# Moving the gate transpose and output-bias steps into the expert loop, with step counters numbered across the whole run

A Trainium2 kernel in raw Bass, reviewed for correctness before it was run.

## The reference

~~~python
import numpy as np
import jax
import jax.numpy as jnp
def _softmax(x, axis=-1):
    return jax.nn.softmax(x, axis=axis)
def _gelu(x):
    return jax.nn.gelu(x, approximate=True)
def _silu(x):
    return jax.nn.silu(x)
def _sigmoid(x):
    return jax.nn.sigmoid(x)
def _layernorm(x, axis=-1, eps=1e-05):
    m = jnp.mean(x, axis=axis, keepdims=True)
    v = jnp.var(x, axis=axis, keepdims=True)
    return (x - m) / jnp.sqrt(v + eps)
def _scatter_add(tgt, idx, src, axis=0):
    return tgt.at[idx].add(src)
def _segment_sum(src, seg, n):
    return jax.ops.segment_sum(src, seg, n)
kernel_name = 'mk_decoder_postln_d2_seqx_r8_db3805'
def setup_inputs(seed: int=0):
    np.random.seed(seed)
    _w = jnp.asarray
    def _rec_inputs():
        import jax
        import jax.numpy as jnp
        _rk = jax.random.key(seed)
        x = -0.0005207 + 1.001 * jax.random.normal(jax.random.fold_in(_rk, 1), (64, 64, 128), jnp.float32)
        _lenS = 64 - jax.random.randint(jax.random.fold_in(_rk, 7), (64,), 0, max(1, 64 // 4) + 1, jnp.int32)
        _lenS2 = 64 - jax.random.randint(jax.random.fold_in(_rk, 8), (64,), 0, max(1, 64 // 4) + 1, jnp.int32)
        _ctx_512P = jax.random.normal(jax.random.fold_in(_rk, 11), (64, 16, 64), jnp.float32)
        _ctx_512c = jax.random.dirichlet(jax.random.fold_in(_rk, 511), 0.3 * jnp.ones((16,), jnp.float32), (64, 64))
        _ctx_512t = jnp.einsum('bsk,bkd->bsd', _ctx_512c, _ctx_512P)
        _ctx_512t = _ctx_512t * jax.lax.rsqrt(jnp.mean(jnp.square(_ctx_512t)) + 1e-12) * 0.953939
        ctx_512 = 0.502058 + 0.29099 * (_ctx_512t + 0.3 * jax.random.normal(jax.random.fold_in(_rk, 611), (64, 64, 64), jnp.float32))
        itok_BxS2xS_0_7 = jax.random.randint(jax.random.fold_in(_rk, 12), (64, 64, 64), 0, 8, jnp.int32)
        return (x, ctx_512, itok_BxS2xS_0_7)
    x, ctx_512, itok_BxS2xS_0_7 = _rec_inputs()
    def _L0_attn_setup():
        import jax, jax.numpy as jnp
        import numpy as np
        D = 128
        H = 16
        key = jax.random.key(seed)
        ks = jax.random.split(key, 5)
        x = jax.random.normal(ks[0], (2, 256, D), dtype=jnp.float32)
        s = 0.02
        W_attn = jax.random.normal(ks[1], (D, 3 * D), dtype=jnp.float32) * s
        b_attn = jnp.zeros((3 * D,), dtype=jnp.float32)
        W_proj = jax.random.normal(ks[2], (D, D), dtype=jnp.float32) * s
        b_proj = jnp.zeros((D,), dtype=jnp.float32)
        return {'x': x, 'W_attn': W_attn, 'b_attn': b_attn, 'W_proj': W_proj, 'b_proj': b_proj}
    _L0_attn_all = _L0_attn_setup()
    _L0_attn_in = {k: v for k, v in _L0_attn_all.items() if k in ('W_attn', 'b_attn', 'W_proj', 'b_proj')}
    del _L0_attn_all
    def _L0_xattn_setup():
        import jax, jax.numpy as jnp
        import numpy as np
        key = jax.random.key(seed)
        k1, k2, k3, k4, k5 = jax.random.split(key, 5)
        B, K, S, E, I, D = (4, 2, 64, 8, 128, 256)
        x = jax.random.normal(k1, (B, S, I), dtype=jnp.float32)
        weights = jax.random.uniform(k2, (B, K, S), dtype=jnp.float32)
        ensembles = jax.random.randint(k3, (B, K, S), 0, E, dtype=jnp.int64)
        lim1 = float(np.sqrt(6.0 / (D + I)))
        proj_in = jax.random.uniform(k4, (E, D, I), dtype=jnp.float32, minval=-lim1, maxval=lim1)
        proj_out = jax.random.uniform(k5, (E, I, D), dtype=jnp.float32, minval=-lim1, maxval=lim1)
        return {'x': x, 'weights': weights, 'ensembles': ensembles, 'proj_in': proj_in, 'proj_out': proj_out}
    _L0_xattn_all = _L0_xattn_setup()
    _L0_xattn_in = {k: v for k, v in _L0_xattn_all.items() if k in ('proj_in', 'proj_out')}
    del _L0_xattn_all
    def _L0_ffn_setup():
        import jax, jax.numpy as jnp
        import numpy as np
        D_MODEL = 128
        N_EXPERTS = 8
        TOP_K = 2
        key = jax.random.key(seed)
        ks = jax.random.split(key, 8)
        d, e = (D_MODEL, N_EXPERTS)
        s = 1.0 / np.sqrt(d)
        return {'x': jax.random.normal(ks[0], (4, 256, d), dtype=jnp.float32), 'W_gate': jax.random.uniform(ks[1], (d, e), jnp.float32, -s, s), 'b_gate': jax.random.uniform(ks[2], (e,), jnp.float32, -s, s), 'W1': jax.random.uniform(ks[3], (e, d, d), jnp.float32, -s, s), 'b1': jax.random.uniform(ks[4], (e, d), jnp.float32, -s, s), 'W2': jax.random.uniform(ks[5], (e, d, d), jnp.float32, -s, s), 'b2': jax.random.uniform(ks[6], (e, d), jnp.float32, -s, s)}
    _L0_ffn_all = _L0_ffn_setup()
    _L0_ffn_in = {k: v for k, v in _L0_ffn_all.items() if k in ('W_gate', 'b_gate', 'W1', 'b1', 'W2', 'b2')}
    del _L0_ffn_all
    def _L1_attn_setup():
        import jax, jax.numpy as jnp
        import numpy as np
        key = jax.random.key(seed)
        x = jax.random.normal(key, (8, 512, 128), dtype=jnp.float32)
        return {'x': x}
    _L1_attn_all = _L1_attn_setup()
    _L1_attn_in = {k: v for k, v in _L1_attn_all.items() if k in ()}
    del _L1_attn_all
    def _L1_xattn_setup():
        import jax, jax.numpy as jnp
        import numpy as np
        B, LQ, LK = (8, 256, 256)
        QD, KD, VD = (128, 64, 64)
        key = jax.random.key(seed)
        ks = jax.random.split(key, 9)
        s = 0.02
        return {'query': jax.random.normal(ks[0], (B, LQ, QD), jnp.float32), 'key': jax.random.normal(ks[1], (B, LK, KD), jnp.float32), 'value': jax.random.normal(ks[2], (B, LK, VD), jnp.float32), 'Wq': jax.random.normal(ks[3], (QD, QD), jnp.float32) * s, 'bq': jnp.zeros((QD,), jnp.float32), 'Wk': jax.random.normal(ks[4], (KD, QD), jnp.float32) * s, 'bk': jnp.zeros((QD,), jnp.float32), 'Wv': jax.random.normal(ks[5], (VD, QD), jnp.float32) * s, 'bv': jnp.zeros((QD,), jnp.float32)}
    _L1_xattn_all = _L1_xattn_setup()
    _L1_xattn_in = {k: v for k, v in _L1_xattn_all.items() if k in ('Wq', 'bq', 'Wk', 'bk', 'Wv', 'bv')}
    del _L1_xattn_all
    def _L1_ffn_setup():
        import jax, jax.numpy as jnp
        import numpy as np
        N_EMBD = 128
        NUM_EXPERTS = 8
        TOP_K = 2
        D_FF = 4 * N_EMBD
        B, S = (4, 256)
        key = jax.random.key(seed)
        ks = jax.random.split(key, 7)
        scale = lambda fan_in: 1.0 / np.sqrt(fan_in)
        x = jax.random.normal(ks[0], (B, S, N_EMBD), dtype=jnp.float32)
        W_router = jax.random.normal(ks[1], (N_EMBD, NUM_EXPERTS), dtype=jnp.float32) * scale(N_EMBD)
        b_router = jnp.zeros((NUM_EXPERTS,), dtype=jnp.float32)
        W1 = jax.random.normal(ks[2], (NUM_EXPERTS, N_EMBD, D_FF), dtype=jnp.float32) * scale(N_EMBD)
        b1 = jnp.zeros((NUM_EXPERTS, D_FF), dtype=jnp.float32)
        W2 = jax.random.normal(ks[3], (NUM_EXPERTS, D_FF, N_EMBD), dtype=jnp.float32) * scale(D_FF)
        b2 = jnpp = jnp.zeros((NUM_EXPERTS, N_EMBD), dtype=jnp.float32)
        return {'x': x, 'W_router': W_router, 'b_router': b_router, 'W1': W1, 'b1': b1, 'W2': W2, 'b2': b2}
    _L1_ffn_all = _L1_ffn_setup()
    _L1_ffn_in = {k: v for k, v in _L1_ffn_all.items() if k in ('W_router', 'b_router', 'W1', 'b1', 'W2', 'b2')}
    del _L1_ffn_all
    return {'x': x, 'ctx_512': ctx_512, 'itok_BxS2xS_0_7': itok_BxS2xS_0_7, 'L0_attn_W_attn': _L0_attn_in['W_attn'], 'L0_attn_b_attn': _L0_attn_in['b_attn'], 'L0_attn_W_proj': _L0_attn_in['W_proj'], 'L0_attn_b_proj': _L0_attn_in['b_proj'], 'L0_xattn_proj_in': _L0_xattn_in['proj_in'], 'L0_xattn_proj_out': _L0_xattn_in['proj_out'], 'L0_ffn_W_gate': _L0_ffn_in['W_gate'], 'L0_ffn_b_gate': _L0_ffn_in['b_gate'], 'L0_ffn_W1': _L0_ffn_in['W1'], 'L0_ffn_b1': _L0_ffn_in['b1'], 'L0_ffn_W2': _L0_ffn_in['W2'], 'L0_ffn_b2': _L0_ffn_in['b2'], 'L1_xattn_Wq': _L1_xattn_in['Wq'], 'L1_xattn_bq': _L1_xattn_in['bq'], 'L1_xattn_Wk': _L1_xattn_in['Wk'], 'L1_xattn_bk': _L1_xattn_in['bk'], 'L1_xattn_Wv': _L1_xattn_in['Wv'], 'L1_xattn_bv': _L1_xattn_in['bv'], 'L1_ffn_W_router': _L1_ffn_in['W_router'], 'L1_ffn_b_router': _L1_ffn_in['b_router'], 'L1_ffn_W1': _L1_ffn_in['W1'], 'L1_ffn_b1': _L1_ffn_in['b1'], 'L1_ffn_W2': _L1_ffn_in['W2'], 'L1_ffn_b2': _L1_ffn_in['b2']}
def reference(x, ctx_512, itok_BxS2xS_0_7, L0_attn_W_attn, L0_attn_b_attn, L0_attn_W_proj, L0_attn_b_proj, L0_xattn_proj_in, L0_xattn_proj_out, L0_ffn_W_gate, L0_ffn_b_gate, L0_ffn_W1, L0_ffn_b1, L0_ffn_W2, L0_ffn_b2, L1_xattn_Wq, L1_xattn_bq, L1_xattn_Wk, L1_xattn_bk, L1_xattn_Wv, L1_xattn_bv, L1_ffn_W_router, L1_ffn_b_router, L1_ffn_W1, L1_ffn_b1, L1_ffn_W2, L1_ffn_b2):
    import jax
    import jax.numpy as jnp
    def _L0_attn_ref(x, W_attn, b_attn, W_proj, b_proj):
        import jax, jax.numpy as jnp
        import numpy as np
        D = 128
        H = 16
        B, S, E = x.shape
        hd = E // H
        qkv = x @ W_attn + b_attn
        q, k, v = jnp.split(qkv, 3, axis=-1)
        q = q.reshape(B, S, H, hd).transpose(0, 2, 1, 3)
        k = k.reshape(B, S, H, hd).transpose(0, 2, 1, 3)
        v = v.reshape(B, S, H, hd).transpose(0, 2, 1, 3)
        att = jnp.einsum('bhqd,bhkd->bhqk', q, k) * (1.0 / jnp.sqrt(jnp.float32(hd)))
        causal = jnp.tril(jnp.ones((S, S), dtype=bool))
        att = jnp.where(causal, att, -jnp.inf)
        att = jax.nn.softmax(att, axis=-1)
        y = jnp.einsum('bhqk,bhkd->bhqd', att, v)
        y = y.transpose(0, 2, 1, 3).reshape(B, S, E)
        return y @ W_proj + b_proj
    def _L0_xattn_ref(x, weights, ensembles, proj_in, proj_out):
        import jax, jax.numpy as jnp
        import numpy as np
        E = proj_in.shape[0]
        h = jax.nn.relu(jnp.einsum('edi,bsi->bsed', proj_in, x))
        o = jnp.einsum('eid,bsed->bsei', proj_out, h)
        onehot = jax.nn.one_hot(ensembles, E, dtype=x.dtype)
        gate = jnp.einsum('bks,bkse->bse', weights, onehot)
        return jnp.einsum('bsei,bse->bsi', o, gate)
    def _L0_ffn_ref(x, W_gate, b_gate, W1, b1, W2, b2):
        import jax, jax.numpy as jnp
        import numpy as np
        D_MODEL = 128
        N_EXPERTS = 8
        TOP_K = 2
        B, T, d = x.shape
        xf = x.reshape(-1, d)
        scores = xf @ W_gate + b_gate
        topk_val, topk_idx = jax.lax.top_k(scores, TOP_K)
        onehot = jax.nn.one_hot(topk_idx, N_EXPERTS, dtype=xf.dtype)
        w = jnp.einsum('nk,nke->ne', topk_val, onehot)
        h = jax.nn.relu(jnp.einsum('nd,edh->neh', xf, W1) + b1)
        y = jnp.einsum('neh,ehd->ned', h, W2) + b2
        out = jnp.einsum('ned,ne->nd', y, w)
        return out.reshape(B, T, d)
    def _L1_attn_ref(x):
        import jax, jax.numpy as jnp
        import numpy as np
        B, T, C = x.shape
        tril = jnp.tril(jnp.ones((T, T), dtype=jnp.float32))
        attn = jnp.where(tril == 0, -jnp.inf, jnp.zeros((T, T), dtype=jnp.float32))
        attn = jax.nn.softmax(attn, axis=-1)
        return jnp.einsum('ts,bsc->btc', attn, x)
    def _L1_xattn_ref(query, key, value, Wq, bq, Wk, bk, Wv, bv):
        import jax, jax.numpy as jnp
        import numpy as np
        B, LQ, LK = (8, 256, 256)
        QD, KD, VD = (128, 64, 64)
        q = jnp.einsum('bld,de->ble', query, Wq) + bq
        k = jnp.einsum('bld,de->ble', key, Wk) + bk
        v = jnp.einsum('bld,de->ble', value, Wv) + bv
        scores = jnp.einsum('bqe,bke->bqk', q, k)
        attn = jax.nn.softmax(scores, axis=-1)
        out = jnp.einsum('bqk,bke->bqe', attn, v)
        return out
    def _L1_ffn_ref(x, W_router, b_router, W1, b1, W2, b2):
        import jax, jax.numpy as jnp
        import numpy as np
        N_EMBD = 128
        NUM_EXPERTS = 8
        TOP_K = 2
        D_FF = 4 * N_EMBD
        B, S = (4, 256)
        Bv, Sv, D = x.shape
        flat_x = x.reshape(-1, D)
        T = flat_x.shape[0]
        logits = flat_x @ W_router + b_router
        top_vals, top_idx = jax.lax.top_k(logits, TOP_K)
        neg_inf = jnp.full_like(logits, -jnp.inf)
        sparse_logits = neg_inf.at[jnp.arange(T)[:, None], top_idx].set(top_vals)
        router_weights = jax.nn.softmax(sparse_logits, axis=-1)
        final_output = jnp.zeros_like(flat_x)
        for e in range(NUM_EXPERTS):
            expert_mask = jnp.any(top_idx == e, axis=-1)
            h = jax.nn.relu(flat_x @ W1[e] + b1[e])
            y = h @ W2[e] + b2[e]
            w = router_weights[:, e] * expert_mask.astype(x.dtype)
            final_output = final_output + y * w[:, None]
        return final_output.reshape(Bv, Sv, D)
    x = _layernorm(x + _L0_attn_ref(x, L0_attn_W_attn, L0_attn_b_attn, L0_attn_W_proj, L0_attn_b_proj), axis=-1)
    x = _layernorm(x + _L0_xattn_ref(x, ctx_512, itok_BxS2xS_0_7, L0_xattn_proj_in, L0_xattn_proj_out), axis=-1)
    x = _layernorm(x + _L0_ffn_ref(x, L0_ffn_W_gate, L0_ffn_b_gate, L0_ffn_W1, L0_ffn_b1, L0_ffn_W2, L0_ffn_b2), axis=-1)
    x = _layernorm(x + _L1_attn_ref(x), axis=-1)
    x = _layernorm(x + _L1_xattn_ref(x, ctx_512, ctx_512, L1_xattn_Wq, L1_xattn_bq, L1_xattn_Wk, L1_xattn_bk, L1_xattn_Wv, L1_xattn_bv), axis=-1)
    x = _layernorm(x + _L1_ffn_ref(x, L1_ffn_W_router, L1_ffn_b_router, L1_ffn_W1, L1_ffn_b1, L1_ffn_W2, L1_ffn_b2), axis=-1)
    return x
_drawn_inputs = setup_inputs
def setup_inputs(seed=0):
    import zlib
    import numpy as np
    out = dict(_drawn_inputs(seed))
    spreads = {'L0_attn_b_attn': (0.0, 0.1),
     'L0_attn_b_proj': (0.0, 0.1),
     'L1_xattn_bq': (0.0, 0.8),
     'L1_xattn_bk': (0.0, 0.8),
     'L1_xattn_bv': (0.0, 0.1),
     'L1_ffn_b_router': (0.0, 0.1),
     'L1_ffn_b1': (0.0, 0.1),
     'L1_ffn_b2': (0.0, 0.1)}
    factors = {'L1_xattn_Wq': 5.546, 'L1_xattn_Wk': 4.942}
    for name, (base, spread) in spreads.items():
        noise = np.random.default_rng([zlib.crc32(name.encode()), seed]).standard_normal(out[name].shape)
        drawn = base * np.exp(spread * noise) if base else spread * noise
        out[name] = jnp.asarray(drawn.astype(out[name].dtype))
    for name, factor in factors.items():
        out[name] = (out[name] * factor).astype(out[name].dtype)
    return out
~~~

## The kernel before

This version passed the check below.

Parts that the change does not touch are left out, as marked.

~~~python
from contextlib import ExitStack
import concourse.bass as bass
from concourse import mybir
F32 = mybir.dt.float32
F32R = mybir.dt.float32r
BF16 = mybir.dt.bfloat16
I32 = mybir.dt.int32
U32 = mybir.dt.uint32
ALU = mybir.AluOpType
ACT = mybir.ActivationFunctionType
AX = mybir.AxisListType
P = 128
D = 128
S = 64
TILES = 4
G = TILES * P
SEQS = G // S
STREAMS = 2
H = 16
HD = D // H
PAIRS = H // 2
E = 8
CD = 64
VW = 4 * HD + 2
LIGHT = 4
EPS = 1e-5
LNS = 6
CHUNKS = {2: 2, 3: 1, 6: 4}
ATT_SCALE = float(HD) ** -0.5
CLEARED = 1 + 2 * STREAMS
CONSTS_IN = 32
ACT_SET_UP = 3
ATT_PACK = [("ident", P, P), ("parity", P, 2), ("pair_mask", P, PAIRS), ("vmask", P, D), ("outmask", P, 2),
            ("mean_w", P, P), ("iota", P, E), ("eps", P, 1), ("w_attn", P, 3 * D),
            ("b_attn", P, 3), ("w_proj", P, D), ("b_proj", 1, D), ("w_xk", CD, D), ("b_xk", P, 1), ("w_xv", CD, D)]
FFN_PACK = [("w_xq", P, D), ("b_xq", P, 1), ("b_xv", P, D)] + [
    x for st in (3, 6) for x in ((f"b_in{st}", P, E * CHUNKS[st]), (f"b_out{st}", E, D),
                                 (f"w_gate{st}", P, E), (f"b_gate{st}", P, E))]
MASK_PACK = [("identb", P, P), ("causal", P, PAIRS * S)]
def width(columns):
    return sum(n for _, _, n in columns)
PIECE = 512
PIECES = sum(CHUNKS.values()) * E * P // PIECE
SPLIT_EARLY = (CHUNKS[2] + CHUNKS[3]) * E * P // PIECE
def piece_at(k):
    a = k * PIECE
    for st, n in CHUNKS.items():
        if a < n * E * P:
            return st, a
        a -= n * E * P
SPLIT = (0, 1, 4)
WHOLE = (1, 3, 4)
EXP_LN_SET = "natural_log_exp_and_others"
def norm(s, n):
    turn = [("ln_turn", s, n)] if n in SPLIT + WHOLE else []
    return [("ln_stats", s, n), ("ln_scale", s, n)] + turn + ([("ln_split", s, n)] if n in SPLIT else [])
def attention(s):
    out = [("att_in", s), ("ctx_in", s), ("att_qk", s), ("att_v", s), ("ctx_kv", s)]
    out += [("att_keys", s, 0), ("att_keys", s, 1)]
    for b in range(SEQS + 2):
        if b < SEQS:
            out.append(("att_scores", s, b))
        if b in (2, 4):
            out.append(("att_keys", s, b // 2 + 1))
        if 1 <= b <= SEQS:
            out.append(("att_turn", s, b - 1))
        if b >= 2:
            out.append(("att_values", s, b - 2))
        if b == SEQS // 2 + 2:
            out.append(("att_join", s, 0))
    return out + [("gates", s), ("att_join", s, 1), ("att_out", s)] + norm(s, 0)
def experts(s, stage):
    out = [("up", s, stage, 0)]
    for e in range(E):
        if e + 1 < E:
            out.append(("up", s, stage, e + 1))
        out.append(("down", s, stage, e))
    return out
def router(s, stage):
    return [("router", s, stage), ("gateT", s, stage), ("biases", s, stage)]
def middle(s):
    return ([("cummean", s)] + norm(s, 3) + [("x_q", s), ("x_scores", s), ("x_turn", s), ("x_values", s)]
            + norm(s, 4) + router(s, 6))
def weave(heavy, light):
    out, done = [], 0
    for n, step in enumerate(heavy):
        out.append(step)
        upto = len(light) * (n + 1) // len(heavy)
        out += light[done:upto]
        done = upto
    return out
def plan():
    splits = [("w_split", 0, k) for k in range(PIECES)]
    first = (weave(attention(0), splits[:SPLIT_EARLY]) + experts(0, 2) + norm(0, 1) + router(0, 3) + weave(experts(0, 3), splits[SPLIT_EARLY:])
             + norm(0, 2) + middle(0))
    att0, mid0, mid1 = attention(0), middle(0), middle(1)
    cut = len(att0) // 2
    now = lambda steps: [(x, 0) for x in steps]
    ahead = lambda steps: [(x, 1) for x in steps]
    body = (weave(now(experts(0, 6)), now(attention(1)))
            + weave(now(experts(1, 2)), now(norm(0, 5)) + ahead(att0[:cut]))
            + weave(ahead(att0[cut:]), now(norm(1, 1) + router(1, 3)))
            + now(experts(1, 3))
            + weave(ahead(experts(0, 2)), now(norm(1, 2) + mid1))
            + ahead(norm(0, 1) + router(0, 3)) + ahead(experts(0, 3))
            + weave(now(experts(1, 6)), ahead(norm(0, 2) + mid0))
            + now(norm(1, 5)))
    last = (weave(experts(0, 6), attention(1)) + weave(experts(1, 2), norm(0, 5)) + norm(1, 1) + router(1, 3)
            + experts(1, 3) + norm(1, 2) + middle(1) + experts(1, 6) + norm(1, 5))
    return now(first), body, now(last)
LIGHT_USES = {"att_in": 1, "att_qk": 2, "att_v": 2, "ctx_in": 2, "ctx_kv": 2, "att_scores": 1, "att_turn": 1,
              "att_values": 1, "att_join": 1, "att_out": 1, "ln_turn": 1, "router": 1, "gateT": 1, "biases": 1,
              "cummean": 1, "x_q": 1, "x_scores": 1, "x_turn": 1, "x_values": 2}
LINKS = {"att_scores": 1, "att_values": 2, "ln_stats": 2, "ln_scale": 3, ("router", 3): 5, ("router", 6): 8,
         "x_scores": 1, "x_values": 2}
def counts(step):
    kind = step[0]
    return {"light": LIGHT_USES.get(kind, 0), "link": LINKS.get(kind, LINKS.get((kind, step[-1]), 0)),
            "chunk": CHUNKS[step[2]] if kind == "up" else 0, "expert": kind == "down"}
class Part:
    def __init__(self, steps, before, passes):
        self.steps, self.before, self.each, self.passes = steps, dict(before), {}, passes
        run = {k: 0 for k in before}
        for step, _ in steps:
            self.each[step] = dict(run)
            for k, n in counts(step).items():
                run[k] += n
        self.total = run
    def at(self, it):
        return Place(self, it)
class Place:
    def __init__(self, part, it):
        self.part, self.it = part, it
        self.looped = not isinstance(it, int)
    def first(self, what, step):
        return self.part.each[step][what]
    def count(self, what, n, ring=1):
        whole = (self.part.before[what] + n) // ring
        return self.it * (self.part.total[what] // ring) + whole if self.looped else whole
    def nth(self, ahead, per, more):
        return self.it * per + (ahead * per + more)
def decoder(nc, t):
    passes = t["x"].shape[0] * S // G // STREAMS
    zero = {"light": 0, "link": 0, "chunk": 0, "expert": 0}
    head, body, tail = plan()
    head = Part(head, zero, passes)
    body = Part(body, head.total, passes)
    tail = Part(tail, {k: head.total[k] + (passes - 1) * body.total[k] for k in zero}, passes)
    assert all(x.total[k] % n == 0 for x in (head, body) for k, n in (("light", LIGHT), ("chunk", 2), ("expert", 2)))
    with ExitStack() as ctx:
        def sb(name, shape, dt=F32):
            return ctx.enter_context(nc.sbuf_tensor(name, shape, dt))
        def sem(name):
            return ctx.enter_context(nc.semaphore(name))
        def sems(name, n):
            return [sem(f"{name}{i}") for i in range(n)]
        def cut(tile, columns):
            out, at = {}, 0
            for name, rows, n in columns:
                out[name] = tile[0:rows, at:at + n]
                at += n
            return out
        att_pack = sb("att_pack", [P, width(ATT_PACK)])
        ffn_pack = sb("ffn_pack", [P, width(FFN_PACK)])
        mask_pack = sb("mask_pack", [P, width(MASK_PACK)], BF16)
        small = cut(att_pack, ATT_PACK) | cut(ffn_pack, FFN_PACK) | cut(mask_pack, MASK_PACK)
        ident, parity, pair_mask, vmask, outmask = (small[k] for k in ("ident", "parity", "pair_mask", "vmask", "outmask"))
        mean_w, iota, eps = (small[k] for k in ("mean_w", "iota", "eps"))
        w_attn, b_attn, w_proj, b_proj = (small[k] for k in ("w_attn", "b_attn", "w_proj", "b_proj"))
        w_xq, b_xq, w_xk, b_xk, w_xv, b_xv = (small[k] for k in ("w_xq", "b_xq", "w_xk", "b_xk", "w_xv", "b_xv"))
# ... lines 171 to 178 left out
        w_out = {st: sb(f"w_out{st}", [P, E, CHUNKS[st], D]) for st in CHUNKS}
        def each(name, shape, dt=F32):
            return [sb(f"{name}{s}", shape, dt) for s in range(STREAMS)]
        xin = each("xin", [P, TILES, D])
        ctx_k = each("ctx_k", [CD, SEQS, S])
        ctx_l = each("ctx_l", [P, TILES, S])
        tok_i = each("tok_i", [CD, SEQS, S], I32)
        x = each("x", [P, TILES, D])
        z = each("z", [P, TILES, D])
        xT = each("xT", [P, G])
        x_hi = each("x_hi", [P, G], F32R)
        x_lo = each("x_lo", [P, G], F32R)
        gate = each("gate", [P, TILES, E])
        gate2 = each("gate2", [P, TILES, E])
        xkT = each("xkT", [P, G])
        xv = each("xv", [P, TILES, D + 2])
        probs2 = each("probs2", [P, TILES, P])
        stats = each("stats", [P, TILES, 6])
        meanvar = each("meanvar", [P, TILES, 2])
        var_eps = each("var_eps", [P, TILES])
        ln_var = each("ln_var", [P, TILES])
        rough = each("rough", [P, TILES])
        newton = each("newton", [P, 2, TILES])
        rstd = each("rstd", [P, TILES])
        q_m = sb("q_m", [P, SEQS, 2, S])
        kT = sb("kT", [P, SEQS, S])
# ... lines 205 to 231 left out
        hit = sb("hit", [P, TILES, 2, E])
        gateT = ctxT[0:E].rearrange("p (t q) -> p t q", t=TILES)
        xqT = heads[:, 0:SEQS // 2].rearrange("p b d -> p (b d)")
        max2 = sb("max2", [P, TILES])
# ... lines 236 to 238 left out
        light = ctx.enter_context(nc.psum_tensor("light", [P, LIGHT, 512], F32))
        hid = ctx.enter_context(nc.psum_tensor("hid", [P, 2, 512], F32))
        mix = ctx.enter_context(nc.psum_tensor("mix", [P, 2, 512], F32))
# ... lines 242 to 258 left out
        mix_full = sems("mix_full", 2)
        mix_done = sems("mix_done", 2)
        cleared = sem("cleared")
        ones_set = sem("ones_set")
# ... lines 263 to 285 left out
        def piece(parts, k):
            st, a = piece_at(k)
            return parts[st][:].rearrange("p e h -> p (e h)")[:, a:a + PIECE]
        block = ctx.enter_context(nc.Block())
        @block.sync
        def _(sp):
# ... lines 292 to 308 left out
            with sp.Fori(0, passes - 1) as it:
                for s in range(STREAMS):
                    sp.wait_ge(x_done[s], it * LNS + 1)
                    sp.wait_ge(x_done[s], 1)
                    load(s, it * STREAMS + (STREAMS + s))
                for s in range(STREAMS):
                    sp.wait_ge(x_done[s], it * LNS + LNS)
                    sp.wait_ge(x_done[s], LNS)
                    store(s, it * STREAMS + s)
                    sp.wait_ge(x_out[s], it * 16 + 16)
                    sp.sem_inc(x_stored[s], 1)
            for s in range(STREAMS):
# ... lines 321 to 325 left out
        def _(pool):
# ... lines 327 to 336 left out
            def run(at):
                def read_out(step, more=0):
                    u = at.first("light", step) + more
                    pool.wait_ge(light_done[u % LIGHT], at.count("light", u, LIGHT) + 1)
                def full(step):
                    u = at.first("light", step)
                    pool.wait_ge(light_full[u % LIGHT], at.count("light", u, LIGHT) + 1)
                for step, ahead in at.part.steps:
                    kind, s = step[:2]
                    if kind == "att_in":
                        full(step)
                        pool.wait_ge(bias_done, 1)
                        pool.tensor_tensor(xin[s][:], xin[s][:],
                                           att_bias[:].unsqueeze(1).to_broadcast([P, TILES, D]),
                                           ALU.add).then_inc(biased[s], 1)
                    elif kind == "ctx_in":
                        read_out(step)
                        pool.tensor_tensor(idle_pool[:], eps, eps, ALU.mult)
                        for e in range(E):
# ... lines 356 to 358 left out
                            pool.tensor_tensor(picked[:, e], picked[:, e], gate_src[:, 0],
                                               ALU.mult).then_inc(picked_done, 1)
                    elif kind == "ln_turn" and step[2] == 3:
                        full(step)
                        pool.tensor_tensor(x[s][:], x[s][:], b_xv.unsqueeze(1).to_broadcast([P, TILES, D]),
                                           ALU.add).then_inc(biased[s], 1)
            run(head.at(0))
            with pool.Fori(0, passes - 1) as it:
                run(body.at(it))
            run(tail.at(passes - 1))
        @block.scalar
        def _(act):
# ... lines 371 to 387 left out
            def run(at):
                def full(u):
                    act.wait_ge(light_full[u % LIGHT], at.count("light", u, LIGHT) + 1)
                def read_out(u):
                    act.wait_ge(light_done[u % LIGHT], at.count("light", u, LIGHT) + 1)
                def bank(u):
                    return light[:, u % LIGHT]
                for step, ahead in at.part.steps:
                    kind, s = step[:2]
                    u = at.first("light", step)
                    seqs = lambda a: a.rearrange("p (b q) -> p b q", b=SEQS)
                    tiles = lambda a: a.rearrange("p (t q) -> p t q", t=TILES)
                    if kind == "w_split":
                        k = step[2]
# ... lines 402 to 450 left out
                    elif kind == "ln_turn":
# ... lines 452 to 454 left out
                        if step[2] in SPLIT:
                            act.activation(x_hi[s][:], bank(u), ACT.Copy).then_inc(x_hi_done[s], 1)
                        else:
                            ins.then_inc(light_done[u % LIGHT], 1)
                    elif kind == "up":
                        stage, e = step[2:]
                        m = at.first("expert", ("down", s, stage, e))
                        for c in range(CHUNKS[stage]):
                            n = at.first("chunk", step) + c
                            act.wait_ge(hid_full[n % 2], at.count("chunk", n, 2) + 1)
                            if c == 0:
                                act.wait_ge(mix_full[m % 2], at.count("expert", m, 2))
                            k = e * CHUNKS[stage] + c
                            act.activation(hidden[:, m % 2, c], hid[:, n % 2], ACT.Relu,
                                           bias=b_in[stage][:, k:k + 1] if stage in b_in else 0.0
                                           ).then_inc(hid_done[n % 2], 1)
                    elif kind == "router" and step[2] == 6:
                        act.wait_ge(gap_done, at.nth(ahead, STREAMS, s + 1))
                        act.activation(gap_exp[:], gap[:], ACT.Exp).then_inc(gap_exp_done, 1)
                    elif kind == "gateT":
                        full(u)
                        act.activation(gateT, tiles(bank(u)[0:E]), ACT.Copy).then_inc(light_done[u % LIGHT], 1)
                    elif kind == "x_q":
                        full(u)
                        act.activation(xqT, bank(u), ACT.Identity, bias=b_xq[:, 0:1]).then_inc(light_done[u % LIGHT], 1)
                    elif kind == "x_scores":
                        read_out(u)
                        for hb in range(2):
                            rows = slice(S * hb, S * hb + S)
                            act.activation(probs2[s][rows, :, S * hb:S * hb + S], shifted2[rows],
                                           ACT.Exp).then_inc(probs2_done, 1)
                    elif kind == "x_turn":
                        full(u)
                        act.activation(probs2T, tiles(bank(u)), ACT.Copy).then_inc(light_done[u % LIGHT], 1)
            act.wait_ge(small_in, 16)
            run(head.at(0))
            with act.Fori(0, passes - 1) as it:
                act.preload_act_table_set(EXP_LN_SET)
                run(body.at(it))
            run(tail.at(passes - 1))
        @block.vector
        def _(dve):
            dve.wait_ge(consts_in, CONSTS_IN)
            dve.wait_ge(cleared, CLEARED)
            dve.wait_ge(ones_set, 2)
            dve.wait_ge(small_in, 16)
            def run(at):
                linked = [0, 0]
                def link(ins):
                    ins.then_inc(dve_step, 1)
                    dve.wait_ge(dve_step, at.count("link", linked[0]) + 1)
                    linked[0] += 1
                def full(u):
                    dve.wait_ge(light_full[u % LIGHT], at.count("light", u, LIGHT) + 1)
                    return light[:, u % LIGHT]
                def link_bank(u, ins):
                    ins.then_inc(light_done[u % LIGHT], 1)
                    dve.wait_ge(light_done[u % LIGHT], at.count("light", u, LIGHT) + 1)
                def carry_wait():
                    dve.memset(idle[:], 0.0)
                tiles = lambda a: a.rearrange("p (t c) -> p t c", t=TILES)
                flat = lambda a: a.rearrange("p t d -> p (t d)")
                for step, ahead in at.part.steps:
                    kind, s = step[:2]
                    u = at.first("light", step)
                    assert linked[0] == at.first("link", step), step
                    if kind == "w_split":
                        k = step[2]
                        dve.wait_ge(w_hi_done, k + 1)
                        dve.tensor_tensor(piece(w_lo, k), w_raw[:, k % 2], piece(w_hi, k).bitcast(F32),
                                          ALU.subtract).then_inc(w_lo_done, 1)
                    elif kind == "att_keys":
                        n = step[2]
                        if n == 0:
                            u = at.first("light", ("att_qk", s)) + 1
                            dve.wait_ge(light_done[u % LIGHT], at.count("light", u, LIGHT) + 1)
                        dve.wait_ge(scores_read, at.nth(ahead, STREAMS * SEQS, s * SEQS + max(0, 2 * n - 2)))
                        for j in range(PAIRS):
# ... lines 533 to 547 left out
                    elif kind == "gates":
                        dve.wait_ge(picked_done, at.nth(ahead, E * STREAMS, (s + 1) * E))
                        dve.tensor_reduce(gate2[s][:].rearrange("p t e -> p e t"),
                                          picked[:].rearrange("p e (t k) -> p e t k", t=TILES), AX.X,
                                          ALU.add).then_inc(gate2_done, 1)
                        dve.wait_ge(gate2_done, at.nth(ahead, STREAMS, s + 1))
                    elif kind == "att_scores":
                        r = step[2] % 2
                        n = (s * SEQS + step[2]) // 2
                        sc = full(u).rearrange("p (a k) -> p a k", a=PAIRS)
                        link(dve.tensor_reduce(row_max[:, r], sc, AX.X, ALU.max))
                        dve.wait_ge(exp_done[r], at.nth(ahead, SEQS * STREAMS // 2, n))
                        dve.tensor_tensor(shifted[:, r], sc,
                                          row_max[:, r].unsqueeze(2).to_broadcast([P, PAIRS, S]),
                                          ALU.subtract).then_inc(light_done[u % LIGHT], 1)
                    elif kind == "att_values":
                        o = tiles(full(u)[:, 0:TILES * VW])
                        link(dve.reciprocal(inv_sum[:], o[:, :, 4 * HD:4 * HD + 2]))
                        link(dve.tensor_tensor(inv_mask[:],
                                               inv_sum[:].rearrange("p t a -> p (t a)").unsqueeze(2).to_broadcast([P, PAIRS, 2]),
                                               outmask.unsqueeze(1).to_broadcast([P, PAIRS, 2]), ALU.mult))
# ... lines 569 to 573 left out
                    elif kind == "att_out":
                        dve.wait_ge(biased[s], at.nth(ahead, 2, 1))
                        y = full(u)
                        link_bank(u, dve.tensor_tensor(flat(z[s][:]), y, flat(xin[s][:]), ALU.add))
                    elif kind == "cummean":
                        y = full(u)
                        link_bank(u, dve.tensor_tensor(flat(z[s][:]), y, flat(x[s][:]), ALU.add))
                    elif kind == "ln_stats":
                        for i in range(TILES):
                            ins = dve.bn_stats(stats[s][:, i], z[s][:, i])
                        link(ins)
                        carry_wait()
                        for i in range(TILES):
                            ins = dve.bn_aggr(meanvar[s][:, i], stats[s][:, i])
                        ins.then_inc(var_done[s], 1)
                        dve.wait_ge(var_done[s], at.nth(ahead, LNS, step[2] + 1))
                        link(dve.tensor_scalar(var_eps[s][:], meanvar[s][:, :, 1], EPS, None, ALU.add))
                    elif kind == "ln_scale":
                        dve.wait_ge(rough_done[s], at.nth(ahead, LNS, step[2] + 1))
                        link(dve.scalar_tensor_tensor(out=newton[s][:, 0], in0=rough[s][:], scalar=-0.5, in1=rough[s][:],
                                                      op0=ALU.mult, op1=ALU.mult))
                        link(dve.tensor_tensor(newton[s][:, 1], newton[s][:, 0], var_eps[s][:], ALU.mult))
                        link(dve.scalar_tensor_tensor(out=rstd[s][:], in0=newton[s][:, 1], scalar=1.5, in1=rough[s][:],
                                                      op0=ALU.add, op1=ALU.mult))
                        if step[2] == 0:
                            dve.wait_ge(x_stored[s], at.nth(ahead, 1, 1))
                        for i in range(TILES):
                            ins = dve.tensor_scalar(x[s][:, i], z[s][:, i], meanvar[s][:, i, 0:1], rstd[s][:, i:i + 1],
                                                    ALU.subtract, ALU.mult)
                        ins.then_inc(x_done[s], 1)
                        dve.wait_ge(x_done[s], at.nth(ahead, LNS, step[2] + 1))
                    elif kind == "ln_split":
                        u = at.first("light", ("ln_turn", s, step[2]))
                        dve.wait_ge(x_hi_done[s], at.nth(ahead, len(SPLIT), SPLIT.index(step[2]) + 1))
                        dve.tensor_tensor(x_lo[s][:], full(u), x_hi[s][:].bitcast(F32),
                                          ALU.subtract).then_inc(light_done[u % LIGHT], 1)
                    elif kind == "down":
                        stage, e = step[2:]
                        m = at.first("expert", step)
                        dve.wait_ge(mix_full[m % 2], at.count("expert", m, 2) + 1)
                        if e > 0:
                            dve.wait_ge(mix_done[(m - 1) % 2], at.count("expert", m - 1, 2) + 1)
                        g = gate2[s] if stage == 2 else gate[s]
                        so_far = x[s] if stage == 2 and e == 0 else z[s]
                        for i in range(TILES):
                            ins = dve.scalar_tensor_tensor(out=z[s][:, i], in0=mix[:, m % 2, i * D:(i + 1) * D],
                                                           scalar=g[:, i, e:e + 1], in1=so_far[:, i],
                                                           op0=ALU.mult, op1=ALU.add)
                        ins.then_inc(mix_done[m % 2], 1)
                        if e == E - 1:
                            dve.wait_ge(mix_done[m % 2], at.count("expert", m, 2) + 1)
                    elif kind == "router":
                        stage = step[2]
                        link_bank(u, dve.tensor_tensor(logits[:], tiles(full(u)[:, 0:TILES * E]),
                                                       b_gate[stage].unsqueeze(1).to_broadcast([P, TILES, E]), ALU.add))
                        carry_wait()
                        for i in range(TILES):
                            ins = dve.max(top[:, i], logits[:, i])
                        link(ins)
                        carry_wait()
                        for i in range(TILES):
                            ins = dve.max_index(top_at[:, i], top[:, i], logits[:, i])
                        link(ins)
                        link(dve.tensor_copy(top_atf[:], top_at[:, :, 0:2]))
                        weights = top[:, :, 0:2]
                        if stage == 6:
                            dve.tensor_tensor(gap[:], top[:, :, 1], top[:, :, 0], ALU.subtract).then_inc(gap_done, 1)
                            dve.wait_ge(gap_exp_done, at.nth(ahead, STREAMS, s + 1))
                            link(dve.tensor_scalar(exp_1[:], gap_exp[:], 1.0, None, ALU.add))
                            link(dve.reciprocal(top_w[:, :, 0], exp_1[:]))
                            link(dve.tensor_tensor(top_w[:, :, 1], gap_exp[:], top_w[:, :, 0], ALU.mult))
                            weights = top_w[:]
                        link(dve.tensor_tensor(hit[:], iota.unsqueeze(1).unsqueeze(1).to_broadcast([P, TILES, 2, E]),
                                               top_atf[:].unsqueeze(3).to_broadcast([P, TILES, 2, E]), ALU.is_equal))
                        link(dve.tensor_tensor(hit[:], hit[:], weights.unsqueeze(3).to_broadcast([P, TILES, 2, E]),
                                               ALU.mult))
                        dve.tensor_tensor(gate[s][:], hit[:, :, 0], hit[:, :, 1], ALU.add).then_inc(gate_done[s], 1)
                    elif kind == "biases":
                        y = full(u)
                        link_bank(u, dve.tensor_tensor(flat(z[s][:]), y, flat(x[s][:]), ALU.add))
                    elif kind == "x_scores":
                        sc = tiles(full(u)[:, 0:TILES * S])
                        link(dve.tensor_reduce(max2[:], sc, AX.X, ALU.max))
                        dve.tensor_tensor(shifted2, sc, max2[:].unsqueeze(2).to_broadcast([P, TILES, S]),
                                          ALU.subtract).then_inc(light_done[u % LIGHT], 1)
                    elif kind == "x_values":
                        dve.wait_ge(biased[s], at.nth(ahead, 2, 2))
                        for half in range(2):
                            o = full(u + half)[:, 0:2 * (D + 2)].rearrange("p (t c) -> p t c", t=2)
                            link(dve.reciprocal(inv2[:, 2 * half:2 * half + 2], o[:, :, D]))
                            for i in range(2):
                                n = 2 * half + i
                                ins = dve.scalar_tensor_tensor(out=z[s][:, n], in0=o[:, i, 0:D], scalar=inv2[:, n:n + 1],
                                                               in1=x[s][:, n], op0=ALU.mult, op1=ALU.add)
                            link_bank(u + half, ins)
                assert linked[0] == at.part.total["link"]
            run(head.at(0))
            with dve.Fori(0, passes - 1) as it:
                run(body.at(it))
            run(tail.at(passes - 1))
        @block.tensor
        def _(pe):
            pe.wait_ge(consts_in, CONSTS_IN)
            pe.matmul(hid[:, 1, 0:D], b_attn[:, 2:3].to_broadcast([P, P]), w_proj, start=True, stop=False)
            pe.matmul(hid[:, 1, 0:D], outmask[0:1, 0:1].to_broadcast([1, P]), b_proj, start=False, stop=True).then_inc(bias_full, 1)
            pe.wait_ge(bias_done, 1)
            pe.wait_ge(cleared, CLEARED)
            pe.wait_ge(ones_set, 2)
            pe.wait_ge(act_set_up, ACT_SET_UP)
            def run(at):
                taken = [-1]
                def take(u):
                    pe.wait_ge(light_done[u % LIGHT], at.count("light", u, LIGHT))
                    taken[0] = u
                    return light[:, u % LIGHT]
                def read_out(step, more=0):
                    u = at.first("light", step) + more
                    if u + LIGHT > taken[0]:
                        pe.wait_ge(light_done[u % LIGHT], at.count("light", u, LIGHT) + 1)
                for step, ahead in at.part.steps:
                    kind, s = step[:2]
                    u = at.first("light", step)
                    b = step[2] if len(step) > 2 else None
                    if kind == "att_in":
                        bank = take(u)
# ... lines 699 to 716 left out
                    elif kind == "ctx_in":
# ... lines 718 to 721 left out
                        pe.matmul(bank[:, 0:2], identb, identb[:, 0:2], start=True, stop=True)
                        for j, src in enumerate((ctx_k[s], tok_f[s])):
                            for i in range(TILES):
                                ins = pe.transpose(bank[:, j * TILES * S + i * S:j * TILES * S + (i + 1) * S],
                                                   src[:, 2 * i:2 * i + 2].rearrange("p b c -> p (b c)"),
                                                   ident[0:CD, 0:CD])
                        ins.then_inc(light_full[u % LIGHT], 1)
                        bank = light[:, (u + 1) % LIGHT]
                        for i in range(TILES):
                            ins = pe.transpose(bank[0:CD, i * P:(i + 1) * P], ctx_l[s][:, i], ident)
# ... lines 732 to 782 left out
                    elif kind == "ln_turn":
# ... lines 784 to 787 left out
                        ins.then_inc(light_full[u % LIGHT], 1)
                    elif kind == "up":
                        stage, e = step[2:]
                        if e == 0:
                            pe.wait_ge(w_lo_done, {2: SPLIT_EARLY - 2, 3: SPLIT_EARLY, 6: PIECES}[stage])
                            if stage == 2:
                                read_out(("ln_turn", s, 0))
                        for c in range(CHUNKS[stage]):
                            n = at.first("chunk", step) + c
                            cols = slice(c * P, (c + 1) * P)
                            pe.wait_ge(hid_done[n % 2], at.count("chunk", n, 2))
                            pe.matmul(hid[:, n % 2], w_hi[stage][:, e, cols], x_lo[s][:], start=True, stop=False)
                            pe.matmul(hid[:, n % 2], w_hi[stage][:, e, cols], x_hi[s][:], start=False, stop=False)
                            pe.matmul(hid[:, n % 2], w_lo[stage][:, e, cols], x_hi[s][:], start=False,
                                      stop=True).then_inc(hid_full[n % 2], 1)
                    elif kind == "down":
                        stage, e = step[2:]
                        m = at.first("expert", step)
                        pe.wait_ge(mix_done[m % 2], at.count("expert", m, 2))
                        if e == 0:
                            pe.wait_ge(w_out_in[stage], 16)
                        cs = CHUNKS[stage]
                        end = at.first("chunk", ("up", s, stage, e)) + cs
                        for n in range(end - min(cs, 2), end):
                            pe.wait_ge(hid_done[n % 2], at.count("chunk", n, 2) + 1)
                        for i in range(TILES):
                            for c in range(cs):
                                ins = pe.matmul(mix[:, m % 2, i * D:(i + 1) * D],
                                                hidden[:, m % 2, c, i * P:(i + 1) * P],
                                                w_out[stage][:, e, c], start=(c == 0), stop=(c == cs - 1))
                        ins.then_inc(mix_full[m % 2], 1)
                    elif kind == "router":
# ... lines 820 to 878 left out
def constants():
# ... lines 880 to 887 left out
    return {
        "ident": f(np.eye(P)), "identb": f(np.eye(P)), "causal": f(np.tile(causal, (1, PAIRS))),
# ... lines 890 to 892 left out
        "iota": f(np.tile(np.arange(E), (P, 1))), "eps": f(np.full((P, 1), EPS)),
    }
def layouts(i):
# ... lines 896 to 899 left out
    return {
# ... lines 901 to 906 left out
        "w_gate3": i["L0_ffn_W_gate"], "b_gate3": c(np.tile(i["L0_ffn_b_gate"], (P, 1))),
        "w_xq": i["L1_xattn_Wq"], "b_xq": i["L1_xattn_bq"].reshape(D, 1), "w_xk": i["L1_xattn_Wk"],
        "b_xk": i["L1_xattn_bk"].reshape(D, 1), "w_xv": i["L1_xattn_Wv"], "b_xv": c(np.tile(i["L1_xattn_bv"], (P, 1))),
        "w_in6": c(i["L1_ffn_W1"].transpose(1, 0, 2)), "w_out6": second(i["L1_ffn_W2"]),
        "b_in6": c(i["L1_ffn_b1"].reshape(E, CHUNKS[6], P).transpose(2, 0, 1).reshape(P, -1)), "b_out6": i["L1_ffn_b2"],
        "w_gate6": i["L1_ffn_W_router"], "b_gate6": c(np.tile(i["L1_ffn_b_router"], (P, 1))),
# ... lines 913 to 921 left out
def kernel(**inputs):
# ... lines 923 to 931 left out
    handles = {k: nc.dram_tensor(f"in_{k}", a.shape, _mybir.dt.from_np(a.dtype), kind="ExternalInput").ap()
               for k, a in arrays.items()}
    handles["out"] = nc.dram_tensor("out_dram", arrays["x"].shape, _mybir.dt.float32, kind="ExternalOutput").ap()
# ... lines 935 to 938 left out
~~~

## The change

The router's follow-up work, the gate transpose and the output-bias product, leaves the critical path between the router and the first expert. Both steps are placed after experts 3 and 4 of the routed stages, so TensorE can start the first up-projections while VectorE is still choosing the top two. The first expert now adds onto `x[s]`, and the biases are added onto `z[s]` midway. Ring counters become global, because the head no longer uses a multiple of four light banks.

~~~diff
--- before.py
+++ after.py
@@ -49,8 +49,10 @@
             return st, a
         a -= n * E * P
 SPLIT = (0, 1, 4)
 WHOLE = (1, 3, 4)
+GATES_AT = 3
+BIASES_AT = 4
 EXP_LN_SET = "natural_log_exp_and_others"
 def norm(s, n):
     turn = [("ln_turn", s, n)] if n in SPLIT + WHOLE else []
     return [("ln_stats", s, n), ("ln_scale", s, n)] + turn + ([("ln_split", s, n)] if n in SPLIT else [])
@@ -69,19 +71,23 @@
         if b == SEQS // 2 + 2:
             out.append(("att_join", s, 0))
     return out + [("gates", s), ("att_join", s, 1), ("att_out", s)] + norm(s, 0)
 def experts(s, stage):
-    out = [("up", s, stage, 0)]
-    for e in range(E):
-        if e + 1 < E:
-            out.append(("up", s, stage, e + 1))
+    return [(s, stage, e) for e in range(E)]
+def products(mixtures):
+    out = [("up", *mixtures[0])]
+    for n, (s, stage, e) in enumerate(mixtures):
+        if n + 1 < len(mixtures):
+            out.append(("up", *mixtures[n + 1]))
         out.append(("down", s, stage, e))
+        if stage != 2 and e == GATES_AT:
+            out.append(("gateT", s, stage))
+        if stage != 2 and e == BIASES_AT:
+            out.append(("biases", s, stage))
     return out
-def router(s, stage):
-    return [("router", s, stage), ("gateT", s, stage), ("biases", s, stage)]
 def middle(s):
     return ([("cummean", s)] + norm(s, 3) + [("x_q", s), ("x_scores", s), ("x_turn", s), ("x_values", s)]
-            + norm(s, 4) + router(s, 6))
+            + norm(s, 4) + [("router", s, 6)])
 def weave(heavy, light):
     out, done = [], 0
     for n, step in enumerate(heavy):
         out.append(step)
@@ -90,24 +96,25 @@
         done = upto
     return out
 def plan():
     splits = [("w_split", 0, k) for k in range(PIECES)]
-    first = (weave(attention(0), splits[:SPLIT_EARLY]) + experts(0, 2) + norm(0, 1) + router(0, 3) + weave(experts(0, 3), splits[SPLIT_EARLY:])
-             + norm(0, 2) + middle(0))
+    part = lambda s, stage: products(experts(s, stage))
+    first = (weave(attention(0), splits[:SPLIT_EARLY]) + part(0, 2) + norm(0, 1) + [("router", 0, 3)]
+             + weave(part(0, 3), splits[SPLIT_EARLY:]) + norm(0, 2) + middle(0))
     att0, mid0, mid1 = attention(0), middle(0), middle(1)
     cut = len(att0) // 2
     now = lambda steps: [(x, 0) for x in steps]
     ahead = lambda steps: [(x, 1) for x in steps]
-    body = (weave(now(experts(0, 6)), now(attention(1)))
-            + weave(now(experts(1, 2)), now(norm(0, 5)) + ahead(att0[:cut]))
-            + weave(ahead(att0[cut:]), now(norm(1, 1) + router(1, 3)))
-            + now(experts(1, 3))
-            + weave(ahead(experts(0, 2)), now(norm(1, 2) + mid1))
-            + ahead(norm(0, 1) + router(0, 3)) + ahead(experts(0, 3))
-            + weave(now(experts(1, 6)), ahead(norm(0, 2) + mid0))
+    body = (weave(now(part(0, 6)), now(attention(1)))
+            + weave(now(part(1, 2)), now(norm(0, 5)) + ahead(att0[:cut]))
+            + weave(ahead(att0[cut:]), now(norm(1, 1) + [("router", 1, 3)]))
+            + now(part(1, 3))
+            + weave(ahead(part(0, 2)), now(norm(1, 2) + mid1))
+            + ahead(norm(0, 1) + [("router", 0, 3)]) + ahead(part(0, 3))
+            + weave(now(part(1, 6)), ahead(norm(0, 2) + mid0))
             + now(norm(1, 5)))
-    last = (weave(experts(0, 6), attention(1)) + weave(experts(1, 2), norm(0, 5)) + norm(1, 1) + router(1, 3)
-            + experts(1, 3) + norm(1, 2) + middle(1) + experts(1, 6) + norm(1, 5))
+    last = (weave(part(0, 6), attention(1)) + weave(part(1, 2), norm(0, 5)) + norm(1, 1) + [("router", 1, 3)]
+            + part(1, 3) + norm(1, 2) + middle(1) + part(1, 6) + norm(1, 5))
     return now(first), body, now(last)
 LIGHT_USES = {"att_in": 1, "att_qk": 2, "att_v": 2, "ctx_in": 2, "ctx_kv": 2, "att_scores": 1, "att_turn": 1,
               "att_values": 1, "att_join": 1, "att_out": 1, "ln_turn": 1, "router": 1, "gateT": 1, "biases": 1,
               "cummean": 1, "x_q": 1, "x_scores": 1, "x_turn": 1, "x_values": 2}
@@ -132,12 +139,11 @@
     def __init__(self, part, it):
         self.part, self.it = part, it
         self.looped = not isinstance(it, int)
     def first(self, what, step):
-        return self.part.each[step][what]
+        return self.part.before[what] + self.part.each[step][what]
     def count(self, what, n, ring=1):
-        whole = (self.part.before[what] + n) // ring
-        return self.it * (self.part.total[what] // ring) + whole if self.looped else whole
+        return self.it * (self.part.total[what] // ring) + n // ring if self.looped else n // ring
     def nth(self, ahead, per, more):
         return self.it * per + (ahead * per + more)
 def decoder(nc, t):
     passes = t["x"].shape[0] * S // G // STREAMS
@@ -145,9 +151,9 @@
     head, body, tail = plan()
     head = Part(head, zero, passes)
     body = Part(body, head.total, passes)
     tail = Part(tail, {k: head.total[k] + (passes - 1) * body.total[k] for k in zero}, passes)
-    assert all(x.total[k] % n == 0 for x in (head, body) for k, n in (("light", LIGHT), ("chunk", 2), ("expert", 2)))
+    assert all(body.total[k] % n == 0 for k, n in (("light", LIGHT), ("chunk", 2), ("expert", 2)))
     with ExitStack() as ctx:
         def sb(name, shape, dt=F32):
             return ctx.enter_context(nc.sbuf_tensor(name, shape, dt))
         def sem(name):
@@ -498,9 +504,9 @@
             dve.wait_ge(cleared, CLEARED)
             dve.wait_ge(ones_set, 2)
             dve.wait_ge(small_in, 16)
             def run(at):
-                linked = [0, 0]
+                linked = [at.part.before["link"]]
                 def link(ins):
                     ins.then_inc(dve_step, 1)
                     dve.wait_ge(dve_step, at.count("link", linked[0]) + 1)
                     linked[0] += 1
@@ -613,9 +619,9 @@
                         dve.wait_ge(mix_full[m % 2], at.count("expert", m, 2) + 1)
                         if e > 0:
                             dve.wait_ge(mix_done[(m - 1) % 2], at.count("expert", m - 1, 2) + 1)
                         g = gate2[s] if stage == 2 else gate[s]
-                        so_far = x[s] if stage == 2 and e == 0 else z[s]
+                        so_far = x[s] if e == 0 else z[s]
                         for i in range(TILES):
                             ins = dve.scalar_tensor_tensor(out=z[s][:, i], in0=mix[:, m % 2, i * D:(i + 1) * D],
                                                            scalar=g[:, i, e:e + 1], in1=so_far[:, i],
                                                            op0=ALU.mult, op1=ALU.add)
@@ -648,10 +654,12 @@
                         link(dve.tensor_tensor(hit[:], hit[:], weights.unsqueeze(3).to_broadcast([P, TILES, 2, E]),
                                                ALU.mult))
                         dve.tensor_tensor(gate[s][:], hit[:, :, 0], hit[:, :, 1], ALU.add).then_inc(gate_done[s], 1)
                     elif kind == "biases":
+                        m = at.first("expert", ("down", s, step[2], BIASES_AT))
+                        dve.wait_ge(mix_done[m % 2], at.count("expert", m, 2) + 1)
                         y = full(u)
-                        link_bank(u, dve.tensor_tensor(flat(z[s][:]), y, flat(x[s][:]), ALU.add))
+                        link_bank(u, dve.tensor_tensor(flat(z[s][:]), y, flat(z[s][:]), ALU.add))
                     elif kind == "x_scores":
                         sc = tiles(full(u)[:, 0:TILES * S])
                         link(dve.tensor_reduce(max2[:], sc, AX.X, ALU.max))
                         dve.tensor_tensor(shifted2, sc, max2[:].unsqueeze(2).to_broadcast([P, TILES, S]),
@@ -665,9 +673,9 @@
                                 n = 2 * half + i
                                 ins = dve.scalar_tensor_tensor(out=z[s][:, n], in0=o[:, i, 0:D], scalar=inv2[:, n:n + 1],
                                                                in1=x[s][:, n], op0=ALU.mult, op1=ALU.add)
                             link_bank(u + half, ins)
-                assert linked[0] == at.part.total["link"]
+                assert linked[0] == at.part.before["link"] + at.part.total["link"]
             run(head.at(0))
             with dve.Fori(0, passes - 1) as it:
                 run(body.at(it))
             run(tail.at(passes - 1))
~~~

## The check

The check is the build for the chip, then a run in the instruction-level simulator with its race detector on. The run must end, and the outputs must be finite and agree with the reference within bounds. The ways it can end:

A. it passes
B. a data race: two accesses to the same memory (SBUF, PSUM or DRAM) that nothing orders, a PSUM bank conflict among them
C. a semaphore race: a wait that different increments can meet, or an increment or clear that is not ordered with a wait and can change what the wait sees
D. deadlock or hang: instructions wait on each other for ever, whether the build finds the cycle, the simulator stops, or the run times out
E. NaN or inf turns up in an output or on the way
F. wrong values: finite, but they differ from the reference by more than the check allows
G. a read of memory that was never written or still holds another tile's data, or an access out of bounds
H. the build refuses the kernel: no space, an operand or instruction that the hardware rules do not allow, or a check of the builder such as low-precision accumulation
I. the chip stops the program with an error

## The review, before the run

**Least trusted place: `gate[s]`, written and read on VectorE.**

The router ends with `dve.tensor_tensor(gate[s][:], hit[:, :, 0], hit[:, :, 1], ALU.add).then_inc(gate_done[s], 1)`. VectorE does not wait on `gate_done` there. The reader is `down`, with `scalar=g[:, i, e:e + 1]` and `g = gate[s]` for stages 3 and 6.

- **Before the change** the steps ran router, gateT, biases, then experts. The gate transpose needs the finished gate, ScalarE copies it, and TensorE multiplies it by the biases. VectorE's `biases` step then waits in `full(u)` for that product. That chain proved the gate write complete before any `down`.
- **After the change** the order is router, `up 0`, `up 1`, `down 0`, and gateT comes only after `down 3`.

In the head, `down(0,3,0)` has m = 8. VectorE waits for `mix_full[0]` ≥ 5 and skips the `e > 0` wait. TensorE's increment needs:
- `mix_done[0]` ≥ 4, which is older work;
- `w_out_in`;
- `hid_done`, from ScalarE's Relu, which itself waits only on `hid_full` and an old `mix_full`;
- `w_lo_done` ≥ 6, from splits issued before the router.

None of these follows the gate write. No split falls between the two either: 8 splits woven over 18 steps give `8*(n+1)//18` = 0, 0, 1 for n = 0, 1, 2, and n = 2 is `down 0` itself. So `down 0` is the next VectorE instruction after the gate write and reads it as a pointer scalar.

The Trainium skill's VectorE page says program order and the pipeline drain do not make this safe. It reports a per-partition scalar written by the preceding op being read stale. The kernel elsewhere waits for every such pair, for example with `link`, `link_bank`, the `gate2_done` wait after `gates`, and the `mix_done[(m - 1) % 2]` wait between experts. Only `gate` relied on the removed chain.

The same adjacency appears for (1,3) and (0,3) in the body, and for (1,3) and (1,6) in the tail. In the body, stage 6 of stream 1 has linked VectorE work between router and `down`.

**`x_lo` before `up` of stage 3.** The old gateT wait also covered it. It is now ordered only if the router's unseen TensorE code waits for the `ln_turn` bank. This is probably fine, and a miss would be the same kind of fault.

**Counters.** `first` now includes `before`, and `count` gives `it * (total // ring) + n // ring`. This is exact because the body total is a multiple of each ring. The head loses two light uses and the body loses and gains two, so the body assertion holds. The head has 16 experts and 24 chunks, both even. `linked` starts at `before["link"]`, which matches both assertions.

**Trip numbering.** `gateT(0,6)` moves from `ahead` to `now`. The head has already run both of stream 0's routers for pass 0, so `nth` with `ahead` = 0 names the right gate.

**`gateT` shares `ctxT`.** Attention has 41 steps woven over 18. `ctx_kv` (index 4) is emitted after heavy step 2, and gateT is heavy step 9. ScalarE's copy waits on a bank filled by later TensorE work, so the earlier reads are finished. The next `ctx_in` comes after `biases`. Safe.

**`z[s]`.** `biases` waits on `mix_done` of expert 4 and `link_bank` waits before expert 5. Expert 0 starts from `x[s]`, whose write is covered by the `x_done` wait. The sum is the same apart from rounding order.

**Deadlock.** The four compute engines walk one plan, and each step depends only on earlier ones. `read_out` compares global indices with global `taken`. Safe.

**Shapes, PSUM banks, dtypes.** No operand changes shape or dtype. The ring index is computed alike on every engine.

Chances: A 0.08, B 0.83, C 0.01, D 0.02, E 0.01, F 0.03, G 0.01, H 0.01, I 0.00.

Forecast: B

## The result

The version failed with a data race.

~~~text
RaceCondition: Single-core race (core 0)
READ(gate0) without proper synchronization with prior op WRITE(gate0) which is DVE instruction #173, but this READ is only synchronized with DVE instructions through #172.
Prior Instruction I-1904 : DVE TensorTensor wait:S[dve_step]>=39 out=[dt.float32@gate0_set:[[32, 128], [1, 32]]] in=[dt.float32@hit_set:[[64, 128], [16, 4], [1, 8]], dt.float32@hit_set+8:[[64, 128], [16, 4], [1, 8]]] op=AluOpType.add  update:S[gate_done0]++1
Current Instruction I-1906 : DVE TensorScalarPtr wait:S[mix_full0]>=5 out=[dt.float32@z0_set:[[512, 128], [1, 128]]] in=[dt.float32@mix_set:[[1024, 128], [1, 128]], dt.float32@gate0_set:[[32, 128], [1, 1]], dt.float32@x0_set:[[512, 128], [1, 128]]] op0=AluOpType.mult reverse0=False op1=AluOpType.add reverse1=False apply_transpose=False is_tensor_scalar_addr=False is_scalar_tensor_tensor=True is_tensor_tensor_scan=False negate_second_output=False 
~~~

## The repair

A later version passed the same check. Against the failing version:

~~~diff
--- before.py
+++ after.py
@@ -613,18 +613,20 @@
                         dve.wait_ge(x_hi_done[s], at.nth(ahead, len(SPLIT), SPLIT.index(step[2]) + 1))
                         dve.tensor_tensor(x_lo[s][:], full(u), x_hi[s][:].bitcast(F32),
                                           ALU.subtract).then_inc(light_done[u % LIGHT], 1)
                     elif kind == "down":
                         stage, e = step[2:]
                         m = at.first("expert", step)
                         dve.wait_ge(mix_full[m % 2], at.count("expert", m, 2) + 1)
                         if e > 0:
                             dve.wait_ge(mix_done[(m - 1) % 2], at.count("expert", m - 1, 2) + 1)
+                        elif stage != 2:
+                            dve.wait_ge(gate_done[s], at.nth(ahead, 2, {3: 1, 6: 2}[stage]))
                         g = gate2[s] if stage == 2 else gate[s]
                         so_far = x[s] if e == 0 else z[s]
                         for i in range(TILES):
                             ins = dve.scalar_tensor_tensor(out=z[s][:, i], in0=mix[:, m % 2, i * D:(i + 1) * D],
                                                            scalar=g[:, i, e:e + 1], in1=so_far[:, i],
                                                            op0=ALU.mult, op1=ALU.add)
                         ins.then_inc(mix_done[m % 2], 1)
                         if e == E - 1:
                             dve.wait_ge(mix_done[m % 2], at.count("expert", m, 2) + 1)
~~~

## Why

**The fault.** The router's last VectorE instruction writes the gate: `dve.tensor_tensor(gate[s][:], hit[:, :, 0], hit[:, :, 1], ALU.add).then_inc(gate_done[s], 1)`. It increments `gate_done[s]`, but VectorE does not wait on that semaphore. In `down`, VectorE reads the same tile as a per-partition scalar, `scalar=g[:, i, e:e + 1]`, with `g = gate2[s] if stage == 2 else gate[s]`.

Before the change, `router(s, stage)` returned router, gateT, biases, and the experts followed. In `biases`, VectorE waited in `y = full(u)` for a bank that TensorE fills. ScalarE supplies `gateT` for that product, by copying a bank it waited for. The TensorE lines for these two steps are left out. If they transpose the gate and multiply it by the output biases, as the names say, the wait proved the gate write complete. The earlier version passed, which fits.

`products` moves gateT after expert 3 and biases after expert 4. The first expert's `down` now comes before both, so in the head nothing on its path follows the gate write.

**The message, by numbers.**
- Head links before the gate write: attention gives 8 for `att_scores` and 16 for `att_values`; two norms give 5 each; the stage 3 router gives 5. The sum is 39, which is the prior instruction's `wait:S[dve_step]>=39`. That wait covers the multiply into `hit`, so VectorE is known complete up to there. The write itself, #173, is not covered.
- The reader waits only for `mix_full0` ≥ 5. The eight experts of stage 2 are m = 0 to 7, so `("down", 0, 3, 0)` has m = 8, and 8 // 2 + 1 = 5.
- The reader's operands are tile 0, gate column 0 and `x0`. That fits `i` = 0, `e` = 0 and `so_far = x[s] if e == 0 else z[s]`.

`mix_full[0]` depends on TensorE products and ScalarE's Relu. In the shown lines these need the weights, `x_hi`, `x_lo` and `hid_done`, never the gate. `if e > 0:` skips the `mix_done` wait for expert 0. `up` has no branch in the shown VectorE code, and the first woven split lands after this `down`, so no other step's wait helps.

**The repair.** It adds one branch for expert 0 of stages 3 and 6: `dve.wait_ge(gate_done[s], at.nth(ahead, 2, {3: 1, 6: 2}[stage]))`. The increment is attached to the instruction that writes the gate, so the wait names the missing order directly. This cures the race and does not merely silence the checker.

The counts fit. Each stream runs two routers a pass, one increment each, so stage 3 of pass n needs 2n + 1 and stage 6 needs 2n + 2. In the body, `ahead` adds 2 for stream 0's stage 3, which belongs to the next pass. Stage 6 of stream 0 is `now`; the head has already given two increments, so 2 is right on the first trip.

Experts 1 to 7 follow on the same engine after that wait, so they need no wait of their own. Stage 2 reads `gate2`, which `gates` already waits for. The remaining lines of the change, the global counters included, are untouched by the repair and passed with it.

**Not settled.** The message reports one race. Whether it would have reported stage 6 or stream 1 as well is not run.

## On a chip

It could: the Trainium skill's VectorE page reports that on trn2 a per-partition scalar written by the preceding VectorE instruction, with no semaphore between, was read stale, so tile 0 of the first expert could use whatever the gate tile held before. The page measured a reduction's result, and says one intervening VectorE instruction removes the effect. Here the reader also waits for `mix_full`, so harm depends on whether that product is ready early; no chip run is shown.

## The review in hindsight

The review forecast the right letter and named the exact pair, the first place and the cause. The deciding step was to ask what had ordered the gate before the move: "That chain proved the gate write complete before any `down`." It then listed what the `up` and `down` steps wait for before `mix_full[0]` ≥ 5 and found "None of these follows the gate write." Checking that no woven split falls before `down 0` closed the last way out.

One flaw is real but small. Its list of similar places leaves out stage 6 of stream 0 on the body's first trip. `first` ends with the router of `middle(0)`, and the body opens with `part(0, 6)` woven with `attention(1)`. Two `up` steps and four attention steps come before that `down`, and the shown VectorE code has no wait for any of them. The left-out lines or the loop entry may order it, so the place belonged among the doubtful ones. The repair's entry for stage 6 covers it.

Its doubt about `x_lo` was left open; the repaired version passed without a change there.

## What to carry to other kernels

When a step moves later to shorten a critical path, list every wait that it contained and ask which later reads depended on it, reads on the same engine included. An increment that the consuming engine waits for neither directly nor through a chain of other engines' waits orders nothing for that engine; here the moved steps had been that chain. On VectorE, a value written by one instruction and used as the next one's scalar operand needs a wait that proves the writer complete, most plainly on the writer's own semaphore, because program order does not supply it.
